# A change to a kernel

A Trainium2 kernel in raw Bass. Each change is traced through the code before it is run; then its result is given, and at the end why.

## The kernel

This version passes the check below. Parts that the changes do not touch are left out, as marked.

~~~python
from contextlib import ExitStack
import concourse.bass as bass
from concourse import mybir
P = 128
ALU = mybir.AluOpType
ACT = mybir.ActivationFunctionType
AX = mybir.AxisListType
F32 = mybir.dt.float32
BF16 = mybir.dt.bfloat16
I32 = mybir.dt.int32
I16 = mybir.dt.int16
BIG = 1.0e38
EPS = 1e-5
def at_least(eng, semaphore, value):
    if isinstance(value, int) and value <= 0:
        return
    eng.wait_ge(semaphore, value)
def at_least_apart(eng, semaphore, value, passed):
    at_least(eng, semaphore, value)
    if not isinstance(value, int):
        eng.sem_inc(passed, 1)
class Chain:
    def __init__(self, eng, semaphore, per_step=0):
        self.eng, self.semaphore, self.per_step = eng, semaphore, per_step
        self.base, self.n = 0, 0
    def start(self, step):
        self.base, self.n = step * self.per_step, 0
    def inc(self, ins):
        self.n += 1
        ins.then_inc(self.semaphore, 1)
    def wait(self):
        at_least(self.eng, self.semaphore, self.base + self.n)
    def link(self, ins):
        self.inc(ins)
        self.wait()
    def end(self):
        assert self.n == self.per_step
def pipeline(eng, steps, unroll, stages):
    for step in range(steps + max(lag for lag, _ in stages)):
        for lag, stage in stages:
            if 0 <= step - lag < steps:
                stage((step - lag) // unroll, (step - lag) % unroll)
def gnn_kernel(nc, x, src, dst, edge_attr, W1, b1, W2, b2, W1a, b1a, g1a, be1a, W2a, b2a,
               W1b, b1b, g1b, be1b, W2b, b2b, out):
    N, C = x.shape
    E = src.shape[0]
    HID = W1a.shape[1]
    assert C == 64 and HID == 128
    J = 4
    BLK = P * J
    STEP = 2 * BLK
    CHUNK_BITS = (4 * BLK).bit_length() - 1
    assert 4 * BLK == 1 << CHUNK_BITS
    CO = 2048
# ... lines 55 to 62 stand in the diff
    NI = 100
    FULL_NI = N // P
    REST = N - FULL_NI * P
    NP = P * NI
# ... lines 67 to 73 stand in the diff
    assert LAST_BLK == NBLK - 1 and TAIL % J == 0 and TAIL > 0
    NB = 10
    NSTEP = NI // NB
    NS = 5
# ... lines 78 to 84 left out
    same_max = dram("same_max", (EP,), BF16)
    same_sum = dram("same_sum", (EP,), BF16)
    recv_table = dram("recv_table", (NP, C))
    send_table = dram("send_table", (NP, C))
    recv_edges = dram("recv_edges", (EP, C))
    max_edges = dram("max_edges", (EP, C))
# ... lines 91 to 95 left out
    stack = ExitStack()
    with stack:
        def tensor(scope, name, shape, dt=F32):
            return scope.enter_context(nc.sbuf_tensor(name, shape, dt))
        def banks(scope, name, shape, dt=F32):
            return scope.enter_context(nc.psum_tensor(name, shape, dt))
        def sem(name):
            phase_sems.append(nc.alloc_semaphore(name))
            return phase_sems[-1]
# ... lines 105 to 109 left out
        nodes = tensor(stack, "nodes", [P, NI, C])
        ident = tensor(stack, "ident", [P, P])
# ... lines 112 to 130 stand in the diff
            for i in range(NB):
                chain.inc(nc.vector.bn_stats(stats[:, i, :], nodes[:, bass.ds(k * NB + i, 1), :].rearrange("p a c -> p (a c)")))
            chain.wait()
# ... lines 134 to 156 left out
        with ExitStack() as s1:
# ... lines 158 to 165 left out
            first_all = tensor(s1, "first_all", [P, NGRP])
# ... lines 167 to 178 stand in the diff
            group_f = tensor(s1, "group_f", [P, NI])
            group_idx = tensor(s1, "group_idx", [P, NI], I32)
# ... lines 181 to 183 left out
            shift_one = tensor(s1, "shift_one", [P, P])
# ... lines 185 to 195 stand in the diff
            b1_all = tensor(s1, "b1_all", [P, C])
            stats = tensor(s1, "stats", [P, NB, 6])
            small = tensor(s1, "small", [P, 8, NB])
            normed = tensor(s1, "normed", [P, 2, NB, C])
            normed_t = tensor(s1, "normed_t", [P, 2, NB // 2, P])
            ps_t = banks(s1, "ps_t", [P, 8, P])
# ... lines 202 to 208 stand in the diff
            masks_made, masks_out = sem("masks_made"), sem("masks_out")
# ... lines 210 to 216 stand in the diff
            last_padded, shifts, starts_shifted = sem("last_padded"), sem("shifts"), sem("starts_shifted")
            floor_made, floor_out = sem("floor_made"), [sem(f"floor_out{i}") for i in range(2)]
            idx_made = sem("idx_made")
            scattered, mid_gathered, mid_out = sem("scattered"), sem("mid_gathered"), sem("mid_out")
# ... lines 221 to 228 left out
            filled, fill_known = sem("filled"), sem("fill_known")
# ... lines 230 to 232 left out
            def _(sp):
# ... lines 234 to 251 left out
                def fill(r, s):
                    at_least(sp, floor_out[s], 16 * r)
                    if not (isinstance(r, int) and r == 0):
                        sp.sem_inc(filled, 1)
                    sp.dma_start(floor_v[:, bass.ds(r * 2 + s, 1), :].rearrange("p n c -> p (n c)"), floor_tile[:, :]).then_inc(floor_out[s], 16)
                pipeline(sp, FILLS, 2, [(0, fill)])
                for s in range(2):
                    sp.wait_ge(floor_out[s], 16 * (FILLS // 2))
                    sp.sem_inc(filled, 1)
                sp.wait_ge(masks_made, 2)
                sp.dma_start(same_sum.rearrange("(p c) -> p c", c=CO), m01[:, :]).then_inc(masks_out, 16)
# ... lines 263 to 286 stand in the diff
                nc.gpsimd.affine_select(out=shift_one[:, :], in_=shift_one[:, :], compare_op=ALU.not_equal, fill=1.0, base=-1,
                                        pattern=[[-1, P]], channel_multiplier=1).then_inc(shifts, 1)
                nc.gpsimd.affine_select(out=shift_wrap[:, :], in_=shift_wrap[:, :], compare_op=ALU.not_equal, fill=1.0, base=P - 1,
                                        pattern=[[-1, P]], channel_multiplier=1).then_inc(shifts, 1)
                pool.wait_ge(groups_out, 16)
                for k in range(SSTEP):
                    pool.wait_ge(group_found, k + 1)
                    at_least(pool, start_made, k - SLOTS + 1)
                    for i in range(NS):
                        col = k * NS + i
                        pool.indirect_dma_start(out=entries[:, k % SLOTS, i, :], out_offset=None, in_=dst_groups,
                                                in_offset=bass.IndirectOffsetOnAxis(ap=group_idx[:, col:col + 1], axis=0)
                                                ).then_inc(entries_in[k % SLOTS], 16)
                pool.wait_ge(idx_made, 1)
                pool.wait_ge(fill_known, 1)
                pool.wait_ge(recv_made, NSTEP)
                for h in range(NI // 2):
# ... lines 304 to 320 stand in the diff
                    mm = nc.tensor.transpose(ps_first[0:1, h, at:at + NCO], firsts[:, g:g + 1], ident[0:NCO, 0:NCO])
                mm.then_inc(firsts_turned, 1)
                pe.wait_ge(row_made, 2)
                for h in range(2):
                    mm = nc.tensor.matmul(ps_first[:, h, 0:NGRP // 2], ones_row[:, :], first_row[:, h * (NGRP // 2):(h + 1) * (NGRP // 2)],
# ... lines 326 to 335 left out
                def product(r, s):
# ... lines 337 to 340 left out
                    for i in range(NB):
                        h = (i % 2) * C
                        mm = nc.tensor.matmul(ps_ab[:, i % 2, i // 2, :], normed_t[h:h + C, s, i // 2, :], w_ab[h:h + C, :], start=True, stop=True)
                    mm.then_inc(ab_made, 1)
                pipeline(pe, NSTEP, 2, [(0, turn), (0, product)])
                pe.wait_ge(start_made, SSTEP)
                pe.wait_ge(last_padded, 1)
# ... lines 348 to 374 stand in the diff
                    at_least(act, signs_summed, NS * k)
# ... lines 376 to 404 left out
                act.dma_start(send_table.rearrange("(i p) c -> p i c", p=P), send_sb[:, :, :]).then_inc(tables_out, 16)
                act.wait_ge(tables_out, 32)
            @block.vector
            def _(dve):
                once = Chain(dve, sem("dve_once"))
                nc.vector.memset(prev_last[:, :], -1).then_inc(dst_padded, 1)
                nc.vector.memset(edge_dst[96:NCO, E - FULL_CO * CO:CO], PAD_DST).then_inc(dst_padded, 1)
                nc.vector.memset(floor_tile[:, :], -BIG).then_inc(floor_made, 1)
                nc.vector.memset(ones_row[:, :], 1.0).then_inc(row_made, 1)
                nc.vector.memset(start_f[:, NI:NI + 1], float(E)).then_inc(last_padded, 1)
                dve.wait_ge(nodes_numbered, 1)
                once.inc(nc.vector.tensor_copy(node_f[:, :], node_i[:, :]))
                nc.vector.tensor_scalar(node_m[:, :], node_i[:, :], 0.5, None, ALU.subtract).then_inc(firsts_ready, 1)
# ... lines 418 to 460 left out
                def add_bias(r, s):
# ... lines 462 to 465 left out
                    nc.vector.tensor_tensor(recv_sb[:, bass.ds(k * NB, NB), :].rearrange("p (q h) c -> p q h c", h=2),
                                            ps_ab[:, :, 0:NB // 2, 0:C].rearrange("p h q c -> p q h c"),
                                            b1_all[:, :].unsqueeze(1).unsqueeze(1).broadcast_to([P, NB // 2, 2, C]), ALU.add).then_inc(recv_made, 1)
                dve.wait_ge(w_in, 16 * 5)
                nc.vector.tensor_tensor(w_ab[:, 0:C], w_ab[:, 0:C], w_ab[:, C:2 * C], ALU.subtract).then_inc(w_made, 1)
# ... lines 471 to 659 stand in the diff
            small = tensor(s3, "small3", [P, 8, NB])
            normed = tensor(s3, "normed3", [P, 2, NB, C])
# ... lines 662 to 664 left out
            idx_copied, mid_in, max_used, var_made, dev_made, normed_made, relu_made, kept = (
                sem(n) for n in ("idx_copied3", "mid_in3", "max_used", "var_made3", "dev_made3", "normed_made3", "relu_made3", "kept"))
            pool_passed, dve_passed = sem("pool_passed3"), sem("dve_passed3")
            block = s3.enter_context(nc.Block())
# ... lines 669 to 675 stand in the diff
                    at_least(sp, relu_made, k + 1)
                    sp.dma_start(table_v[:, bass.ds(k * NB, NB), :], table_rows[:, s, :, :]).then_inc(table_out[s], 16)
# ... lines 678 to 693 left out
            def _(act):
                def step(r, s):
# ... lines 696 to 700 left out
                    nc.scalar.activation(table_rows[:, s, :, :], normed[:, s, :, :], ACT.Relu).then_inc(relu_made, 1)
                    nc.scalar.activation(norm_deg[:, bass.ds(k * NB, NB), 0:C], normed[:, s, :, :], ACT.Relu).then_inc(kept, 1)
# ... lines 703 to 718 stand in the diff
                                                            b2_all[:, :].unsqueeze(1).broadcast_to([P, NB, C]), ALU.add))
                    join_chain.link(nc.vector.tensor_tensor(with_mid[:, :, :], with_mid[:, :, :],
# ... lines 721 to 731 left out
        with ExitStack() as s4:
# ... lines 733 to 767 left out
            def _(sp):
# ... lines 769 to 795 left out
                for q in range(U // 4):
                    sp.wait_ge(stored[q], 16 * (NBLK // U))
            @block.gpsimd
            def _(pool):
                def gather(r, s):
                    k = r * U + s
# ... lines 802 to 808 stand in the diff
# ... lines 809 to 844 left out
                def copy(r, s):
                    k = r * U + s
                    at_least(act, turned, k + 1)
                    nc.scalar.copy(pairs_t[:, s % 2, :], ps_pairs[s % 2][:, :]).then_inc(copied, 1)
# ... lines 849 to 905 left out
        with ExitStack() as s5:
            U = 12
            R = 3
            HR = 4
            JS = CHUNK // P
            HALF = CHUNK // 2
# ... lines 912 to 964 left out
                def turn_back(r, s, h):
                    k = r * U + s
                    if h == 0:
                        at_least(pe, sum_done, 2 * (k + 1))
                    at_least(pe, rows_made, 2 * k + h - 1)
                    for j in range(JS // 2):
                        mm = nc.tensor.transpose(ps_back[h][:, j * P:(j + 1) * P], total[:, s % 2, h * (JS // 2) + j::JS], ident[:, :])
                    mm.then_inc(back_turned, 1)
# ... lines 973 to 983 left out
                def rows_out(r, s, h):
                    k = r * U + s
                    at_least(act, back_turned, 2 * k + h + 1)
                    if h == 0:
                        at_least(act, stored[s % R], 16 * (r * (U // R) + s // R))
                    nc.scalar.copy(rows[:, s % R, h * HALF:(h + 1) * HALF], ps_back[h][:, :]).then_inc(rows_made, 1)
# ... lines 990 to 1009 left out
        with ExitStack() as s6:
            NC = 5
# ... lines 1012 to 1023 left out
            result = tensor(s6, "result", [P, Q, NC, C])
# ... lines 1025 to 1159 left out
~~~

## The check

Each version is built for the chip and then run in the instruction-level simulator with its race detector on. The run must end, and the outputs must be finite and agree with the reference within bounds. A version can fail by a data race, a semaphore race, a deadlock, NaN or inf, wrong values, a read of memory that it has not written, or a refusal by the build. The simulator fills memory that was never written with NaN and refuses most reads of bytes that still belong to an earlier tile.

## Change 1, to the kernel above

~~~diff
--- before.py
+++ after.py
@@ -55,8 +55,15 @@
     NCO = -(-E // CO)
     EP = NCO * CO
     NBLK = EP // BLK
-    HB = NBLK // 2
-    MID = HB * BLK
+    EQ = EP // 4
+    QB = EQ // BLK
+    W = 32
+    JQ = BLK // W
+    BANDS = C // W
+    SRC_BITS = 5
+    assert QB * BLK * 4 == EP and W == 1 << SRC_BITS and JQ == 16 and BANDS == 2
+    IPP = EP // P
+    IDX_A = IPP // W
     GRP = 256
     NGRP = EP // GRP
     PAD_DST = 2 ** 15 - 1
@@ -67,7 +74,7 @@
     NODE_EVERY = 4
     NI_PAD = NBLK // NODE_EVERY
     assert NI <= NI_PAD
-    assert FULL_NI < NI <= 128 and REST > 0 and NBLK % 8 == 0 and HB % 4 == 0
+    assert FULL_NI < NI <= 128 and REST > 0 and NBLK % 8 == 0 and QB % 4 == 0 and IPP % W == 0
     FULL_CO = E // CO
     LAST_BLK = E // BLK
     TAIL = E - LAST_BLK * BLK
@@ -112,19 +119,20 @@
         end_idx = tensor(stack, "end_idx", [P, NI], I32)
         end_row = tensor(stack, "end_row", [P, NI], I32)
         has_edge = tensor(stack, "has_edge", [P, NI])
-        spans_mid = tensor(stack, "spans_mid", [P, NI])
+        spans_mid = tensor(stack, "spans_mid", [P, 3, NI])
         chunks_needed = tensor(stack, "chunks_needed", [1, NI], I32)
-        mids = tensor(stack, "mids", [P, 2], I32)
-        sel2 = tensor(stack, "sel2", [2, P], BF16)
         hid2 = tensor(stack, "hid2", [P, NI * P])
         recv_sb, send_sb = (hid2[:, h * NI * C:(h + 1) * NI * C].rearrange("p (i c) -> p i c", c=C) for h in range(2))
         node_sums = tensor(stack, "node_sums", [P, NI * HID])
         sum_in = node_sums[:, :].rearrange("p (i c) -> p i c", c=HID)
         norm_deg = node_sums[:, 0:NI_PAD * (C + 1)].rearrange("p (i c) -> p i c", c=C + 1)
         src_at = NI_PAD * (C + 1)
-        src_cols = node_sums[:, src_at:src_at + NBLK * J].bitcast(I32).rearrange("p (k j) -> p k j", j=J)
+        KH = NBLK // W
+        src_cols = node_sums[:, src_at:src_at + NBLK * J].bitcast(I32).rearrange("p (k j a) -> p k j a", j=J, a=W)
         spare_at = src_at + NBLK * J
-        assert NI * P >= 2 * NI * C and NI * HID >= spare_at + 4 * BLK + CO + NI
+        src_quarters = node_sums[:, spare_at:spare_at + IPP].bitcast(I32).rearrange("p (b a) -> p b a", a=W)
+        floor_at = spare_at + IPP
+        assert NI * P >= 2 * NI * C and NI * HID >= floor_at + CO + NI and KH * W == NBLK and KH * P == IPP
         def norm_step(chain, k, stats, small, var_made, dev_made, made, result):
             dve = chain.eng
             chain.start(k)
@@ -167,12 +175,14 @@
             ones_row = tensor(s1, "ones_row", [1, P])
             node_i = tensor(s1, "node_i", [P, NI], I32)
             node_f = tensor(s1, "node_f", [P, NI])
-            src_rows = tensor(s1, "src_rows", [P, 4, BLK], I32)
-            src_rows_f = node_sums[:, spare_at:spare_at + 4 * BLK].rearrange("p (g c) -> p g c", c=BLK)
-            floor_tile = node_sums[:, spare_at + 4 * BLK:spare_at + 4 * BLK + CO]
+            mids = tensor(s1, "mids", [P, 3, 2], I32)
+            mid_idx = tensor(s1, "mid_idx", [P, 1], I32)
+            src_rows = tensor(s1, "src_rows", [P, KH, P], I32)
+            quarter_rows = node_sums[:, 0:IPP].bitcast(I32)
+            floor_tile = node_sums[:, floor_at:floor_at + CO]
             smaller = tensor(s1, "smaller", [P, NS, GRP], BF16)
             signs = tensor(s1, "signs", [P, NS, NGRP], BF16)
-            node_m = node_sums[:, spare_at + 4 * BLK + CO:spare_at + 4 * BLK + CO + NI]
+            node_m = node_sums[:, floor_at + CO:floor_at + CO + NI]
             sign_sum = tensor(s1, "sign_sum", [P, NI])
             clamped = tensor(s1, "clamped", [P, NS])
             count = tensor(s1, "count", [P, NS])
@@ -185,11 +195,10 @@
             shift_wrap = tensor(s1, "shift_wrap", [P, P])
             column_end = tensor(s1, "column_end", [1, NI])
             column_end_i = tensor(s1, "column_end_i", [1, NI], I32)
-            end_piece, over_mid = tensor(s1, "end_piece", [1, NI]), tensor(s1, "over_mid", [1, NI])
             fills_needed = tensor(s1, "fills_needed", [1, NI // 2], I32)
             degree, skip, last_edge, spans = (tensor(s1, n, [P, NI]) for n in ("degree", "skip", "last_edge", "spans"))
-            second = tensor(s1, "second", [P, NI])
-            mids_f = tensor(s1, "mids_f", [P, 2])
+            edge_i, in_band, in_row = (tensor(s1, n, [P, NI], I32) for n in ("edge_i", "in_band", "in_row"))
+            mids_f = tensor(s1, "mids_f", [P, 3, 2])
             start_idx = tensor(s1, "start_idx", [P, NI], I32)
             mid_row = tensor(s1, "mid_row", [P, C])
             w_ab = tensor(s1, "w_ab", [P, 2 * C])
@@ -202,7 +211,6 @@
             ps_ab = banks(s1, "ps_ab", [P, 2, 8, P])
             ps_first = banks(s1, "ps_first", [P, 2, 512])
             ps_shifted = ps_first[:, 0, 0:NI]
-            ps_src = ps_first[:, 1, :].rearrange("p (j q) -> p j q", j=J)
             HALF_CO = CO // GRP // 2
             consts = sem("consts")
             dst_in, src_in, x_in, w_in, mid_in = (sem(n) for n in ("dst_in", "src_in", "x_in", "w_in", "mid_in"))
@@ -210,7 +218,7 @@
             dst16_made, groups_out = sem("dst16_made"), sem("groups_out")
             firsts_made, firsts_turned, row_made, firsts_spread = (
                 sem(n) for n in ("firsts_made", "firsts_turned", "row_made", "firsts_spread"))
-            src_f_made, src_turned, src_made = (sem(n) for n in ("src_f_made", "src_turned", "src_made"))
+            src_made = sem("src_made")
             nodes_numbered, firsts_ready, signs_summed = sem("nodes_numbered"), sem("firsts_ready"), sem("signs_summed")
             group_found, entries_in = sem("group_found"), [sem(f"entries_in{i}") for i in range(SLOTS)]
             start_made = sem("start_made")
@@ -263,24 +271,20 @@
                 sp.dma_start(same_max.rearrange("(p c) -> p c", c=CO), mbig[:, :]).then_inc(masks_out, 16)
                 sp.wait_ge(mid_gathered, 16)
                 sp.wait_ge(scattered, 16 * NI)
-                sp.dma_start(recv_edges[1:2, :], mid_row[0:1, :]).then_inc(mid_out, 16)
+                sp.dma_start(recv_edges.rearrange("(q e) c -> q e c", q=4)[1:4, 0, :], mid_row[0:3, :]).then_inc(mid_out, 16)
                 sp.wait_ge(mid_out, 16)
                 sp.wait_ge(masks_out, 32)
             @block.gpsimd
             def _(pool):
                 nc.gpsimd.iota(node_i[:, :], [[P, NI]], base=0, channel_multiplier=1).then_inc(nodes_numbered, 1)
                 nc.gpsimd.memset(nodes[:, FULL_NI:NI, :], 0.0).then_inc(nodes_padded, 1)
-                nc.gpsimd.memset(src_rows[:, 3, :], 0).then_inc(src_padded, 1)
+                nc.gpsimd.memset(src_rows[:, KH - 1, :], 0).then_inc(src_padded, 1)
+                nc.gpsimd.memset(quarter_rows[3 * W:P, E - (P - 1) * IPP:IPP], 0).then_inc(src_padded, 1)
+                nc.gpsimd.memset(mid_idx[:, :], 0).then_inc(src_padded, 1)
                 nc.gpsimd.memset(ident[:, :], 0.0).then_inc(consts, 1)
-                nc.gpsimd.memset(sel2[:, :], 1.0).then_inc(consts, 1)
-                pool.wait_ge(consts, 2)
+                pool.wait_ge(consts, 1)
                 nc.gpsimd.affine_select(out=ident[:, :], in_=ident[:, :], compare_op=ALU.not_equal, fill=1.0, base=0,
                                         pattern=[[-1, P]], channel_multiplier=1).then_inc(consts, 1)
-                nc.gpsimd.affine_select(out=sel2[:, :], in_=sel2[:, :], compare_op=ALU.is_ge, fill=0.0, base=0,
-                                        pattern=[[1, P]], channel_multiplier=-C).then_inc(consts, 1)
-                pool.wait_ge(consts, 4)
-                nc.gpsimd.affine_select(out=sel2[:, :], in_=sel2[:, :], compare_op=ALU.is_ge, fill=0.0, base=C - 1,
-                                        pattern=[[-1, P]], channel_multiplier=C).then_inc(consts, 1)
                 nc.gpsimd.memset(shift_one[:, :], 0.0).then_inc(shifts, 1)
                 nc.gpsimd.memset(shift_wrap[:, :], 0.0).then_inc(shifts, 1)
                 pool.wait_ge(shifts, 2)
@@ -304,17 +308,17 @@
                     needed = pool.value_load(fills_needed[0:1, h:h + 1], min_val=1, max_val=FILLS)
                     pool.wait_ge(filled, needed)
                     pool.sem_inc(pool_passed, 1)
-                    for i in (h, h + NI // 2):
+                    for i in (2 * h, 2 * h + 1):
                         pool.indirect_dma_start(out=recv_edges, out_offset=bass.IndirectOffsetOnAxis(ap=start_idx[:, i:i + 1], axis=0),
                                                 in_=recv_sb[:, i, :], in_offset=None,
                                                 bounds_check=EP - 1, oob_is_err=False).then_inc(scattered, 16)
                 pool.wait_ge(tables_out, 32)
-                pool.wait_ge(mid_in, 16)
+                pool.wait_ge(mid_in, 64)
                 pool.indirect_dma_start(out=mid_row[:, :], out_offset=None, in_=recv_table,
-                                        in_offset=bass.IndirectOffsetOnAxis(ap=mids[:, 1:2], axis=0)).then_inc(mid_gathered, 16)
+                                        in_offset=bass.IndirectOffsetOnAxis(ap=mid_idx[:, 0:1], axis=0)).then_inc(mid_gathered, 16)
             @block.tensor
             def _(pe):
-                pe.wait_ge(consts, 3)
+                pe.wait_ge(consts, 2)
                 pe.wait_ge(firsts_made, 1)
                 for g in range(CO // GRP):
                     h, at = g // HALF_CO, g % HALF_CO * NCO
@@ -348,27 +352,26 @@
                 pe.wait_ge(shifts, 4)
                 nc.tensor.matmul(ps_shifted, shift_one[:, :], start_f[:, 0:NI], start=True, stop=False)
                 nc.tensor.matmul(ps_shifted, shift_wrap[:, :], start_f[:, 1:NI + 1], start=False, stop=True).then_inc(starts_shifted, 1)
-                for g in range(4):
-                    rows = min(P, NBLK - g * P)
-                    pe.wait_ge(src_f_made, g + 1)
-                    at_least(pe, src_made, g)
-                    for j in range(J):
-                        mm = nc.tensor.transpose(ps_src[:, j, 0:rows], src_rows_f[0:rows, g, j::J], ident[0:rows, 0:rows])
-                    mm.then_inc(src_turned, 1)
             @block.scalar
             def _(act):
-                act.dma_start(mids[:, :], dst[MID - 1:MID + 1].partition_broadcast(P)).then_inc(mid_in, 16)
+                for b in range(3):
+                    at = (b + 1) * EQ
+                    act.dma_start(mids[:, b, :], dst[at - 1:at + 1].partition_broadcast(P)).then_inc(mid_in, 16)
+                act.wait_ge(src_padded, 3)
+                with nc.allow_non_contiguous_dma(reason="one element per partition"):
+                    act.dma_start(mid_idx[0:3, :], dst[1:3 * EQ + 1].rearrange("(b e) -> b e", b=3)[:, EQ - 1:EQ]).then_inc(mid_in, 16)
                 for h in range(2):
                     act.dma_start(w_ab[h * C:(h + 1) * C, 0:C], W1[0:C, :]).then_inc(w_in, 16)
                     act.dma_start(w_ab[h * C:(h + 1) * C, C:2 * C], W1[C:2 * C, :]).then_inc(w_in, 16)
                 act.dma_start(b1_all[:, :], b1.partition_broadcast(P)).then_inc(w_in, 16)
-                act.wait_ge(src_padded, 1)
-                for g in range(4):
-                    rows = min(P, LAST_BLK - g * P)
-                    act.dma_start(src_rows[0:rows, g, :],
-                                  src[g * P * BLK:(g * P + rows) * BLK].rearrange("(p c) -> p c", c=BLK)).then_inc(src_in, 16)
-                act.dma_start(src_rows[LAST_BLK - 3 * P:NBLK - 3 * P, 3, 0:TAIL],
-                              src[LAST_BLK * BLK:E].rearrange("(p c) -> p c", p=1)).then_inc(src_in, 16)
+                src_v = src[0:(KH - 1) * W * BLK].rearrange("(k a q f) -> q a k f", a=W, q=4, f=P)
+                last_v = src[(KH - 1) * W * BLK:LAST_BLK * BLK].rearrange("(a q f) -> q a f", q=4, f=P)
+                for q in range(4):
+                    act.dma_start(src_rows[q * W:(q + 1) * W, 0:KH - 1, :], src_v[q]).then_inc(src_in, 16)
+                    act.dma_start(src_rows[q * W:q * W + W - 1, KH - 1, :], last_v[q]).then_inc(src_in, 16)
+                act.dma_start(src_rows[W - 1:W, KH - 1, 0:TAIL], src[LAST_BLK * BLK:E].rearrange("(p c) -> p c", p=1)).then_inc(src_in, 16)
+                act.dma_start(quarter_rows[0:P - 1, :], src[0:(P - 1) * IPP].rearrange("(p c) -> p c", c=IPP)).then_inc(src_in, 16)
+                act.dma_start(quarter_rows[P - 1:P, 0:E - (P - 1) * IPP], src[(P - 1) * IPP:E].rearrange("(p c) -> p c", p=1)).then_inc(src_in, 16)
                 act.wait_ge(firsts_ready, 2)
                 def sum_signs(r, s):
                     k = r * SLOTS + s
@@ -471,189 +474,185 @@
                 pipeline(dve, SSTEP, SLOTS, [(0, find_group), (3, find_start), (1, norm), (4, add_bias)])
                 dve.wait_ge(masks_made, 1)
                 nc.vector.tensor_scalar(mbig[:, :], m01[:, :], 2 * BIG, -BIG, ALU.mult, ALU.add).then_inc(masks_made, 1)
+                dve.wait_ge(src_in, 16 * 11)
+                nc.vector.transpose(src_quarters.rearrange("p b a -> p (b a)").bitcast(F32), quarter_rows[:, :].bitcast(F32)).then_inc(src_made, 1)
+                for k in range(KH):
+                    nc.vector.transpose(src_cols[:, k, :, :].bitcast(F32),
+                                        src_rows[:, k, :].bitcast(F32).rearrange("p (w j) -> p j w", j=J)).then_inc(src_made, 1)
                 def to_row(result, edges, add):
-                    once.link(nc.vector.tensor_scalar(second[:, :], edges, MID - 0.5, float(1 - 2 * MID), ALU.is_gt, ALU.mult))
-                    if add is not None:
-                        once.link(nc.vector.tensor_tensor(second[:, :], second[:, :], add[:, :], ALU.add))
-                    once.link(nc.vector.scalar_tensor_tensor(out=result[:, :], in0=edges, scalar=2.0, in1=second[:, :],
-                                                             op0=ALU.mult, op1=ALU.add))
+                    once.link(nc.vector.tensor_copy(edge_i[:, :], edges))
+                    once.inc(nc.vector.tensor_scalar(in_band[:, :], edge_i[:, :], W - 1, 4, ALU.bitwise_and, ALU.logical_shift_left))
+                    once.link(nc.vector.tensor_scalar(in_row[:, :], edge_i[:, :], SRC_BITS, JQ - 1, ALU.logical_shift_right, ALU.bitwise_and))
+                    once.link(nc.vector.tensor_tensor(in_band[:, :], in_band[:, :], in_row[:, :], ALU.add))
+                    once.link(nc.vector.tensor_scalar(edge_i[:, :], edge_i[:, :], 9, 9, ALU.logical_shift_right, ALU.logical_shift_left))
+                    if add is None:
+                        once.link(nc.vector.tensor_tensor(result, edge_i[:, :], in_band[:, :], ALU.add))
+                    else:
+                        once.link(nc.vector.tensor_tensor(in_row[:, :], edge_i[:, :], in_band[:, :], ALU.add))
+                        nc.vector.tensor_tensor(result, in_row[:, :], add[:, :], ALU.add).then_inc(idx_made, 1)
                 dve.wait_ge(start_made, SSTEP)
                 dve.wait_ge(last_padded, 1)
                 once.link(nc.vector.tensor_scalar(column_end[:, :], start_f[0:1, 1:NI + 1], -1.0, 0.0, ALU.add, ALU.max))
-                once.link(nc.vector.tensor_scalar(over_mid[:, :], column_end[:, :], MID - 0.5, None, ALU.is_gt))
-                once.link(nc.vector.scalar_tensor_tensor(out=end_piece[:, :], in0=over_mid[:, :], scalar=(1.0 - 2 * MID) / 2,
-                                                         in1=column_end[:, :], op0=ALU.mult, op1=ALU.add))
-                once.link(nc.vector.tensor_scalar(column_end_i[:, :], end_piece[:, :], 2.0, None, ALU.mult))
+                once.link(nc.vector.tensor_copy(column_end_i[:, :], column_end[:, :]))
                 once.link(nc.vector.tensor_scalar(column_end_i[:, :], column_end_i[:, :], PIECE_BITS, None, ALU.logical_shift_right))
-                once.link(nc.vector.tensor_scalar(end_piece[:, :], column_end_i[:, :], 1, None, ALU.add))
-                once.link(nc.vector.scalar_tensor_tensor(out=over_mid[:, :], in0=start_f[0:1, 0:NI], scalar=MID - 0.5,
-                                                         in1=over_mid[:, :], op0=ALU.is_lt, op1=ALU.mult))
-                once.link(nc.vector.scalar_tensor_tensor(out=end_piece[:, :], in0=over_mid[:, :], scalar=float(FILLS),
-                                                         in1=end_piece[:, :], op0=ALU.mult, op1=ALU.max))
-                nc.vector.tensor_tensor(fills_needed[:, :], end_piece[:, 0:NI // 2], end_piece[:, NI // 2:NI], ALU.max).then_inc(fill_known, 1)
+                nc.vector.tensor_scalar(fills_needed[:, :], column_end_i[:, 1::2], 1, None, ALU.add).then_inc(fill_known, 1)
                 dve.wait_ge(starts_shifted, 1)
                 once.link(nc.vector.tensor_copy(next_start[:, :], ps_shifted))
                 once.link(nc.vector.tensor_tensor(degree[:, :], next_start[:, :], start_f[:, 0:NI], ALU.subtract))
                 once.link(nc.vector.tensor_scalar(has_edge[:, :], degree[:, :], 0.5, None, ALU.is_gt))
                 once.link(nc.vector.tensor_scalar(skip[:, :], has_edge[:, :], -OUT_OF_RANGE, OUT_OF_RANGE, ALU.mult, ALU.add))
-                to_row(skip, start_f[:, 0:NI], skip)
-                nc.vector.tensor_copy(start_idx[:, :], skip[:, :]).then_inc(idx_made, 1)
+                to_row(start_idx[:, :], start_f[:, 0:NI], skip)
+                dve.wait_ge(src_made, 1 + KH)
                 nc.vector.tensor_copy(norm_deg[:, 0:NI, C], degree[:, :])
                 nc.vector.memset(norm_deg[:, NI:NI_PAD, :], 0.0)
                 once.link(nc.vector.tensor_scalar(last_edge[:, :], next_start[:, :], -1.0, 0.0, ALU.add, ALU.max))
                 nc.vector.tensor_copy(end_idx[:, :], last_edge[:, :])
-                to_row(last_edge, last_edge[:, :], None)
-                nc.vector.tensor_copy(end_row[:, :], last_edge[:, :])
+                dve.wait_ge(idx_made, 1)
+                to_row(end_row[:, :], last_edge[:, :], None)
                 once.link(nc.vector.tensor_copy(column_end_i[:, :], column_end[:, :]))
                 once.link(nc.vector.tensor_scalar(column_end_i[:, :], column_end_i[:, :], CHUNK_BITS, None, ALU.logical_shift_right))
                 once.link(nc.vector.tensor_scalar(chunks_needed[:, :], column_end_i[:, :], 1, None, ALU.add))
-                dve.wait_ge(mid_in, 16)
-                once.link(nc.vector.tensor_copy(mids_f[:, :], mids[:, :]))
-                once.link(nc.vector.tensor_scalar(spans[:, :], node_f[:, :], mids_f[:, 0:1], None, ALU.is_equal))
-                once.link(nc.vector.scalar_tensor_tensor(out=spans[:, :], in0=node_f[:, :], scalar=mids_f[:, 1:2],
-                                                         in1=spans[:, :], op0=ALU.is_equal, op1=ALU.mult))
-                nc.vector.tensor_scalar(spans_mid[:, :], spans[:, :], BIG, -BIG, ALU.mult, ALU.add)
-                dve.wait_ge(src_in, 16 * 5)
-                for g in range(4):
-                    nc.vector.tensor_copy(src_rows_f[:, g, :], src_rows[:, g, :]).then_inc(src_f_made, 1)
-                for g in range(4):
-                    rows = min(P, NBLK - g * P)
-                    dve.wait_ge(src_turned, g + 1)
-                    nc.vector.tensor_copy(src_cols[:, g * P:g * P + rows, :],
-                                          ps_src[:, :, 0:rows].rearrange("p j b -> p b j")).then_inc(src_made, 1)
+                dve.wait_ge(mid_in, 64)
+                once.link(nc.vector.tensor_copy(mids_f[:, :, :], mids[:, :, :]))
+                for b in range(3):
+                    once.link(nc.vector.tensor_scalar(spans[:, :], node_f[:, :], mids_f[:, b, 0:1], None, ALU.is_equal))
+                    once.link(nc.vector.scalar_tensor_tensor(out=spans[:, :], in0=node_f[:, :], scalar=mids_f[:, b, 1:2],
+                                                             in1=spans[:, :], op0=ALU.is_equal, op1=ALU.mult))
+                    once.link(nc.vector.tensor_scalar(spans_mid[:, b, :], spans[:, :], BIG, -BIG, ALU.mult, ALU.add))
         end_phase()
         with ExitStack() as s2:
             U = 4
-            recv_in = tensor(s2, "recv_in", [P, U, J, 2 * C])
-            mask_in = tensor(s2, "mask_in", [2, U, BLK], BF16)
-            send_in = tensor(s2, "send_in", [P, U, J, 2, C])
-            mask = tensor(s2, "mask", [P, 2, BLK])
-            filled = tensor(s2, "filled", [P, 2, BLK])
-            joined = tensor(s2, "joined", [P, 2, BLK])
-            hidden = tensor(s2, "hidden", [P, 2, BLK])
-            maxima = tensor(s2, "maxima", [P, 2, BLK])
-            max_rows = tensor(s2, "max_rows", [P, U, J * 2 * C])
-            w2_twice = tensor(s2, "w2_twice", [P, P])
-            ps_recv = [banks(s2, f"ps_recv{b}", [P, BLK]) for b in range(2)]
-            ps_send = [banks(s2, f"ps_send{b}", [P, BLK]) for b in range(2)]
-            ps_mask = banks(s2, "ps_mask", [P, BLK])
-            ps_msg = banks(s2, "ps_msg", [P, BLK])
-            ps_back = [banks(s2, f"ps_back{b}", [P, J, P]) for b in range(2)]
-            loaded = [sem(f"loaded{i}") for i in range(U)]
+            M = 3
+            TILE = JQ * C
+            def parts(at, n):
+                return hid2[:, at * TILE:(at + n) * TILE].rearrange("p (u f) -> p u f", u=n)
+            recv_in, send_in, max_rows = parts(0, U), parts(U, U), parts(2 * U, U)
+            assert NI * P >= 3 * U * TILE
+            mask = tensor(s2, "mask", [P, U, BLK], BF16)
+            recv_t = tensor(s2, "recv_t", [P, BANDS, BLK])
+            send_t = tensor(s2, "send_t", [P, BANDS, BLK])
+            filled = tensor(s2, "filled", [P, 2, BANDS, BLK])
+            joined = tensor(s2, "joined", [P, 2, BANDS, BLK])
+            hidden = tensor(s2, "hidden", [P, 2, BANDS, BLK])
+            maxima = tensor(s2, "maxima", [P, 2, BANDS, BLK])
+            w2_quarters = tensor(s2, "w2_quarters", [P, BANDS, BANDS, P])
+            ps_msg = [banks(s2, f"ps_msg{b}", [P, BANDS, BLK]) for b in range(M)]
+            recv_got = [sem(f"recv_got{i}") for i in range(U)]
+            mask_got = [sem(f"mask_got{i}") for i in range(U)]
             gathered = [sem(f"gathered{i}") for i in range(U)]
             stored = [sem(f"stored{i}") for i in range(U)]
-            (recv_turned, mask_spread, mask_copied, send_turned, fill_done, join_done, hidden_done, msg_done, max_done,
-             back_turned, rows_made, w2_clear, w2_in) = (
-                sem(n) for n in ("recv_turned", "mask_spread", "mask_copied", "send_turned", "fill_done", "join_done",
-                                     "hidden_done", "msg_done", "max_done", "back_turned", "rows_made", "w2_clear", "w2_in"))
+            (recv_turned, send_turned, fill_done, join_done, hidden_done, msg_done, max_done, rows_made, w2_clear, w2_in) = (
+                sem(n) for n in ("recv_turned", "send_turned", "fill_done", "join_done", "hidden_done", "msg_done", "max_done",
+                                 "rows_made", "w2_clear", "w2_in"))
             fill_start = sem("fill_start")
-            pool_passed, dve_passed = sem("pool_passed2"), sem("dve_passed2")
             block = s2.enter_context(nc.Block())
+            def by_row(tile):
+                return tile.rearrange("p (j b w) -> p b j w", b=BANDS, w=W)
+            def by_band(tile):
+                return tile.rearrange("p b (j w) -> p b j w", w=W)
             @block.sync
             def _(sp):
-                recv_v = recv_edges.rearrange("(k p j t) c -> p k (j t c)", p=P, j=J, t=2)
-                max_v = max_edges.rearrange("(k p j t) c -> p k (j t c)", p=P, j=J, t=2)
-                mask_v = same_max.rearrange("(t k c) -> t k c", t=2, k=HB)
+                recv_v = recv_edges.rearrange("(q k p j) c -> q k p (j c)", q=4, p=W, j=JQ)
+                max_v = max_edges.rearrange("(q k p j) c -> q k p (j c)", q=4, p=W, j=JQ)
+                mask_v = same_max.rearrange("(q k c) -> q k c", q=4, c=BLK)
                 sp.wait_ge(w2_clear, 1)
-                for h in range(2):
-                    sp.dma_start(w2_twice[h * C:(h + 1) * C, h * C:(h + 1) * C], W2).then_inc(w2_in, 16)
+                for q in range(4):
+                    for b in range(BANDS):
+                        sp.dma_start(w2_quarters[q * W:(q + 1) * W, b, :, q * W:(q + 1) * W],
+                                     W2[b * W:(b + 1) * W, :].rearrange("c (d e) -> c d e", e=W)).then_inc(w2_in, 16)
                 def load(r, s):
                     k = r * U + s
                     at_least(sp, recv_turned, k - U + 1)
-                    sp.dma_start(recv_in[:, s, :, :].rearrange("p j c -> p (j c)"), recv_v[:, bass.ds(k, 1), :].rearrange("p a f -> p (a f)")).then_inc(loaded[s], 16)
-                    at_least(sp, mask_spread, k - U + 1)
-                    sp.dma_start(mask_in[:, s, :], mask_v[:, bass.ds(k, 1), :].rearrange("t a c -> t (a c)")).then_inc(loaded[s], 16)
+                    for q in range(4):
+                        sp.dma_start(recv_in[q * W:(q + 1) * W, s, :], recv_v[q, k]).then_inc(recv_got[s], 16)
+                    at_least(sp, max_done, 2 * (k - U + 1))
+                    for q in range(4):
+                        sp.dma_start(mask[q * W:(q + 1) * W, s, :], mask_v[q, k].partition_broadcast(W)).then_inc(mask_got[s], 16)
                 def store(r, s):
                     k = r * U + s
                     at_least(sp, rows_made, k + 1)
-                    sp.dma_start(max_v[:, bass.ds(k, 1), :].rearrange("p a f -> p (a f)"), max_rows[:, s, :]).then_inc(stored[s], 16)
-                pipeline(sp, HB, U, [(0, load), (3, store)])
+                    for q in range(4):
+                        sp.dma_start(max_v[q, k], max_rows[q * W:(q + 1) * W, s, :]).then_inc(stored[s], 16)
+                pipeline(sp, QB, U, [(3, store), (0, load)])
                 for s in range(U):
-                    sp.wait_ge(stored[s], 16 * (HB // U))
+                    sp.wait_ge(stored[s], 64 * (QB // U))
             @block.gpsimd
             def _(pool):
-                nc.gpsimd.memset(w2_twice[:, :], 0.0).then_inc(w2_clear, 1)
+                nc.gpsimd.memset(w2_quarters[:, :, :, :], 0.0).then_inc(w2_clear, 1)
                 def gather(r, s):
                     k = r * U + s
-                    at_least_apart(pool, send_turned, k - U + 1, pool_passed)
-                    for t in range(2):
-                        for j in range(J):
-                            pool.indirect_dma_start(out=send_in[:, s, j, t, :], out_offset=None, in_=send_table,
-                                                    in_offset=bass.IndirectOffsetOnAxis(ap=src_cols[:, t * HB + k, j:j + 1], axis=0)
-                                                    ).then_inc(gathered[s], 16)
-                pipeline(pool, HB, U, [(0, gather)])
+                    at_least(pool, send_turned, k - U + 1)
+                    for j in range(JQ):
+                        m = k * JQ + j
+                        pool.indirect_dma_start(out=send_in[:, s, j * C:(j + 1) * C], out_offset=None, in_=send_table,
+                                                in_offset=bass.IndirectOffsetOnAxis(ap=src_quarters[:, m % IDX_A, m // IDX_A:m // IDX_A + 1], axis=0)
+                                                ).then_inc(gathered[s], 16)
+                pipeline(pool, QB, U, [(0, gather)])
             @block.tensor
             def _(pe):
                 def message(r, s):
                     k = r * U + s
                     at_least(pe, hidden_done, k + 1)
-                    at_least(pe, max_done, k)
-                    nc.tensor.matmul(ps_msg[:, :], w2_twice[:, :], hidden[:, s % 2, :], start=True, stop=True).then_inc(msg_done, 1)
-                def turn_back(r, s):
-                    k = r * U + s
-                    if k == HB - 1:
-                        at_least(pe, max_done, k + 1)
-                    at_least(pe, rows_made, k - 1)
-                    for j in range(J):
-                        mm = nc.tensor.transpose(ps_back[s % 2][:, j, :], maxima[:, s % 2, j::J], ident[:, :])
-                    mm.then_inc(back_turned, 1)
-                def turn_in(r, s):
-                    k = r * U + s
-                    at_least(pe, loaded[s], 32 * (r + 1))
-                    for j in range(J):
-                        mm = nc.tensor.transpose(ps_recv[s % 2][:, j::J], recv_in[:, s, j, :], ident[:, :])
-                    mm.then_inc(recv_turned, 1)
-                    nc.tensor.matmul(ps_mask[:, :], sel2[:, :], mask_in[:, s, :], start=True, stop=True).then_inc(mask_spread, 1)
-                    at_least(pe, gathered[s], 16 * 2 * J * (r + 1))
-                    for j in range(J):
-                        mm = nc.tensor.transpose(ps_send[s % 2][:, j::J], send_in[:, s, j, :, :].rearrange("p t c -> p (t c)"), ident[:, :])
-                    mm.then_inc(send_turned, 1)
-                pe.wait_ge(w2_in, 32)
-                pipeline(pe, HB, U, [(1, message), (2, turn_back), (0, turn_in)])
+                    at_least(pe, max_done, 2 * (k - M + 1))
+                    for d in range(BANDS):
+                        for b in range(BANDS):
+                            mm = nc.tensor.matmul(ps_msg[k % M][:, d, :], w2_quarters[:, b, d, :], hidden[:, s % 2, b, :],
+                                                  start=b == 0, stop=b == BANDS - 1)
+                    mm.then_inc(msg_done, 1)
+                pe.wait_ge(w2_in, 16 * 8)
+                pipeline(pe, QB, U, [(0, message)])
             @block.scalar
             def _(act):
-                def copy_mask(r, s):
-                    k = r * U + s
-                    at_least(act, mask_spread, k + 1)
-                    nc.scalar.copy(mask[:, s % 2, :], ps_mask[:, :]).then_inc(mask_copied, 1)
-                def rows_out(r, s):
-                    k = r * U + s
-                    at_least(act, back_turned, k + 1)
-                    at_least(act, stored[s], 16 * r)
-                    nc.scalar.copy(max_rows[:, s, :], ps_back[s % 2][:, :, :].rearrange("p j q -> p (j q)")).then_inc(rows_made, 1)
                 def relu(r, s):
                     k = r * U + s
                     at_least(act, join_done, k + 1)
-                    nc.scalar.activation(hidden[:, s % 2, :], joined[:, s % 2, :], ACT.Relu).then_inc(hidden_done, 1)
-                pipeline(act, HB, U, [(2, copy_mask), (4, rows_out), (2, relu)])
+                    at_least(act, msg_done, k - 1)
+                    nc.scalar.activation(hidden[:, s % 2, :, :], joined[:, s % 2, :, :], ACT.Relu).then_inc(hidden_done, 1)
+                pipeline(act, QB, U, [(0, relu)])
             @block.vector
             def _(dve):
-                nc.vector.memset(filled[:, 1, BLK - 1:BLK], -BIG).then_inc(fill_start, 1)
-                nc.vector.memset(maxima[:, 1, BLK - 1:BLK], -BIG).then_inc(fill_start, 1)
-                dve.wait_ge(fill_start, 2)
+                for b in range(BANDS):
+                    nc.vector.memset(filled[:, 1, b, BLK - 1:BLK], -BIG).then_inc(fill_start, 1)
+                    nc.vector.memset(maxima[:, 1, b, BLK - 1:BLK], -BIG).then_inc(fill_start, 1)
+                dve.wait_ge(fill_start, 2 * BANDS)
+                def fill(r, s):
+                    k = r * U + s
+                    at_least(dve, recv_got[s], 64 * (r + 1))
+                    at_least(dve, fill_done, 2 * k)
+                    nc.vector.transpose(by_band(recv_t[:, :, :]), by_row(recv_in[:, s, :])).then_inc(recv_turned, 1)
+                    at_least(dve, mask_got[s], 64 * (r + 1))
+                    at_least(dve, recv_turned, k + 1)
+                    at_least(dve, join_done, k - 1)
+                    for b in range(BANDS):
+                        nc.vector.tensor_tensor_scan(filled[:, s % 2, b, :], mask[:, s, :], recv_t[:, b, :],
+                                                     filled[:, 1 - s % 2, b, BLK - 1:BLK], ALU.min, ALU.max).then_inc(fill_done, 1)
+                def join(r, s):
+                    k = r * U + s
+                    at_least(dve, gathered[s], 16 * JQ * (r + 1))
+                    at_least(dve, join_done, k)
+                    nc.vector.transpose(by_band(send_t[:, :, :]), by_row(send_in[:, s, :])).then_inc(send_turned, 1)
+                    at_least(dve, fill_done, 2 * (k + 1))
+                    at_least(dve, send_turned, k + 1)
+                    at_least(dve, hidden_done, k - 1)
+                    nc.vector.tensor_tensor(joined[:, s % 2, :, :], filled[:, s % 2, :, :], send_t[:, :, :], ALU.add).then_inc(join_done, 1)
                 def maximum(r, s):
                     k = r * U + s
                     at_least(dve, msg_done, k + 1)
-                    at_least(dve, max_done, k)
-                    nc.vector.tensor_tensor_scan(maxima[:, s % 2, :], mask[:, s % 2, :], ps_msg[:, :],
-                                                 maxima[:, 1 - s % 2, BLK - 1:BLK], ALU.min, ALU.max).then_inc(max_done, 1)
-                def fill(r, s):
-                    k = r * U + s
-                    at_least(dve, mask_copied, k + 1)
-                    at_least(dve, fill_done, k)
-                    nc.vector.tensor_tensor_scan(filled[:, s % 2, :], mask[:, s % 2, :], ps_recv[s % 2][:, :],
-                                                 filled[:, 1 - s % 2, BLK - 1:BLK], ALU.min, ALU.max).then_inc(fill_done, 1)
-                def join(r, s):
-                    k = r * U + s
-                    at_least(dve, send_turned, k + 1)
-                    at_least(dve, fill_done, k + 1)
-                    nc.vector.tensor_tensor(joined[:, s % 2, :], filled[:, s % 2, :], ps_send[s % 2][:, :], ALU.add).then_inc(join_done, 1)
-                pipeline(dve, HB, U, [(1, maximum), (0, fill), (0, join)])
+                    at_least(dve, rows_made, k - 1)
+                    for b in range(BANDS):
+                        nc.vector.tensor_tensor_scan(maxima[:, s % 2, b, :], mask[:, s, :], ps_msg[k % M][:, b, :],
+                                                     maxima[:, 1 - s % 2, b, BLK - 1:BLK], ALU.min, ALU.max).then_inc(max_done, 1)
+                    at_least(dve, max_done, 2 * (k + 1))
+                    at_least(dve, stored[s], 64 * r)
+                    nc.vector.transpose(max_rows[:, s, :].rearrange("p (j b w) -> p j b w", b=BANDS, w=W),
+                                        maxima[:, s % 2, :, :].rearrange("p b (j w) -> p j b w", w=W)).then_inc(rows_made, 1)
+                pipeline(dve, QB, U, [(0, fill), (0, join), (1, maximum)])
         end_phase()
         with ExitStack() as s3:
             max_in = tensor(s3, "max_in", [P, 2, NB, C])
             node_idx = tensor(s3, "node_idx", [P, 2, NB], I32)
-            mid_max = tensor(s3, "mid_max", [P, C])
+            mid_max = tensor(s3, "mid_max", [P, 3, C])
+            at_mid = tensor(s3, "at_mid", [P, 2, NB, C])
             b2_all = tensor(s3, "b2_all", [P, C])
             with_mid = tensor(s3, "with_mid", [P, NB, C])
             stats = tensor(s3, "stats3", [P, NB, 6])
@@ -669,7 +668,9 @@
             @block.sync
             def _(sp):
                 table_v = norm_table.rearrange("(i p) c -> p i c", p=P)
-                sp.dma_start(mid_max[:, :], max_edges[2 * (MID - 1):2 * MID - 1, :].rearrange("a c -> (a c)").partition_broadcast(P)).then_inc(mid_in, 16)
+                for b in range(3):
+                    last = (b + 1) * EQ - 1
+                    sp.dma_start(mid_max[:, b, :], max_edges[last:last + 1, :].rearrange("a c -> (a c)").partition_broadcast(P)).then_inc(mid_in, 16)
                 sp.dma_start(b2_all[:, :], b2.partition_broadcast(P)).then_inc(mid_in, 16)
                 def store(r, s):
                     k = r * 2 + s
@@ -703,16 +704,21 @@
                 pipeline(act, NSTEP, 2, [(0, step)])
             @block.vector
             def _(dve):
-                dve.wait_ge(mid_in, 32)
-                join_chain = Chain(dve, sem("join_chain"), 4)
+                dve.wait_ge(mid_in, 64)
+                join_chain = Chain(dve, sem("join_chain"), 8)
                 norm_chain = Chain(dve, sem("norm_chain3"), NORM_LINKS)
                 def step(r, s):
                     k = r * 2 + s
                     cols = bass.ds(k * NB, NB)
+                    join_chain.start(k)
+                    for b in range(3):
+                        part = with_mid[:, :, :] if b == 0 else at_mid[:, b - 1, :, :]
+                        join_chain.inc(nc.vector.tensor_tensor(part, mid_max[:, b, :].unsqueeze(1).broadcast_to([P, NB, C]),
+                                                               spans_mid[:, b, cols].unsqueeze(2).broadcast_to([P, NB, C]), ALU.add))
+                    join_chain.wait()
+                    for b in range(2):
+                        join_chain.link(nc.vector.tensor_tensor(with_mid[:, :, :], with_mid[:, :, :], at_mid[:, b, :, :], ALU.max))
                     at_least(dve, max_got[s], 16 * NB * (r + 1))
-                    join_chain.start(k)
-                    join_chain.link(nc.vector.tensor_tensor(with_mid[:, :, :], mid_max[:, :].unsqueeze(1).broadcast_to([P, NB, C]),
-                                                            spans_mid[:, cols].unsqueeze(2).broadcast_to([P, NB, C]), ALU.add))
                     nc.vector.tensor_tensor(with_mid[:, :, :], max_in[:, s, :, :], with_mid[:, :, :], ALU.max).then_inc(max_used, 1)
                     at_least(dve, max_used, k + 1)
                     join_chain.link(nc.vector.tensor_tensor(with_mid[:, :, :], with_mid[:, :, :],
@@ -802,7 +808,7 @@
                     at_least_apart(pool, turned, k - U + 1, pool_passed)
                     for j in range(J):
                         pool.indirect_dma_start(out=pairs[:, s, j, 0:C], out_offset=None, in_=norm_table,
-                                                in_offset=bass.IndirectOffsetOnAxis(ap=src_cols[:, k, j:j + 1], axis=0)
+                                                in_offset=bass.IndirectOffsetOnAxis(ap=src_cols[:, k // W, j, k % W:k % W + 1], axis=0)
                                                 ).then_inc(gathered[s], 16)
                 pipeline(pool, NBLK, U, [(0, gather)])
             @block.tensor
~~~

### Trace

1. Hunks in order.
- Constants: `HB`, `MID` give way to `EQ`, `QB`, `W`=32, `JQ`=16, `BANDS`=2, `IPP`, `IDX_A`; assert changed.
- Persistent tiles: `spans_mid` [P,3,NI]; `sel2` dropped; `src_cols` becomes `p k j a`; `src_quarters`, `floor_at` in `node_sums`.
- Phase 1 tiles: `mids`, `mid_idx`, `src_rows` [P,KH,P], `quarter_rows`, `edge_i`, `in_band`, `in_row`; `ps_src`, `src_f_made`, `src_turned` dropped.
- SP writes three mid rows; Pool does three `src_padded` memsets, `consts` total 2, scatter pairs (2h, 2h+1), `mid_in` 64.
- PE transposes of src removed; ACT loads rewritten.
- DVE: transposes, integer `to_row`, `fills_needed`, three spans. Phase 2 rewritten on four quarters, with `recv_in`, `send_in`, `max_rows` in `hid2` and three `ps_msg`.
- Phase 3: `mid_max` [P,3,C], `at_mid`, chain of 8. Phase 4: new `src_cols` index.

2. Sizes. E is not printed. `NI <= NI_PAD` gives NBLK ≥ 400 and `KH * W == NBLK` asks a multiple of 32. With 416: 6760+1664+1664+2048+100 = 12236 ≤ 12800; 448 needs 13012. The steps use NBLK=416, EQ=53248, QB=104, IPP=1664, IDX_A=52, KH=13. `3*U*TILE` = 12288 ≤ 12800. The tail load `src_rows[W-1:W, KH-1, 0:TAIL]` needs TAIL ≤ 128; TAIL is not printed.

3. Phase 1 counts. `src_in`: 8+1+2 = 11 DMAs, wait `16 * 11`. `mid_in`: 3+1 DMAs, both waiters use 64. `src_padded`: three memsets, ACT waits 3 before the `mid_idx`, `src_rows` and `quarter_rows` loads. `consts`: memset plus select, PE waits 2. `src_made`: 1+13, waited as `1 + KH`. The removed PE block took only waits that guarded `ps_src` and `src_rows_f`.

4. Is every source byte written before the transposes? `src_rows[:,0:12]` comes from `src_v[q]`; `[:,12]` is zeroed, then 31 rows per quarter and the tail are loaded (blocks 384 to 414 are 31 blocks). `quarter_rows`: partitions 0 to 126 are loaded whole, 127 is loaded up to E−127·1664 and zeroed beyond by the memset on 96:128. Nothing is left unwritten. `mid_idx` is zero on partitions 3 to 127, so the gather reads row 0 there.

5. `quarter_rows` overlaps `norm_deg` (columns 0 to 1663). Can the `degree` copy overwrite it early? `dve.wait_ge(src_made, 1 + KH)` stands directly before it.

6. Index layouts. The Trainium skill, "VectorE: DVE Perf Modes", states that the DVE transpose turns 32×32 blocks independently, not 128×128. `src_rows[32q+a,k,f]` = src[(32k+a)·512+128q+f], f=4w+j. So `src_cols[32q+w,k,j,a]` = src[block·512+4(32q+w)+j], the earlier meaning, read as `[k // W, j, k % W]`. `src_quarters[32q+w,b,a]` = src[q·EQ+1664a+32b+w]. Block k, slot j wants q·EQ+32m+w, m=16k+j: m=0 gives (0,0), m=800 gives b=20, a=15, m=1663 gives b=51, a=31. All match. Whether the fp32 view of small integers and the strided operands are accepted, the Trainium skill does not say.

7. `to_row`: row = (e>>9<<9) + (e&31)·16 + ((e>>5)&15). `recv_v` puts row 16p+j on partition 32q+p; the transpose puts it at column 32j+p, the edge offset, which is also the order of `mask`. Edge q·EQ maps to row q·EQ (mid write); edge q·EQ−1 maps to offset 31·16+15 = 511, the row `last`. `mid_idx[b]` = dst[1+b·EQ+EQ−1] = dst[(b+1)·EQ]. Each read-after-write is linked; `once.inc` on `in_band` is covered by the next `link`; `in_row` is reused only after `dve.wait_ge(idx_made, 1)`. Values stay below 2^24.

8. `fills_needed[h]` = (last edge of column 2h+1 >> PIECE_BITS)+1. Starts rise with the column, and rows stay inside their 512-block, so the pair 2h, 2h+1 is covered if a piece holds whole blocks; `PIECE_BITS` and `floor_v` are left out. The unlinked read of `column_end_i` precedes its rewrite by many linked DVE instructions whose completions are waited on.

9. Phase 2 buffers, block k.
- `recv_in[s]`: load waits `recv_turned` ≥ k−3 (k=4: 1, k=103: 100). `mask[s]`: `max_done` ≥ 2(k−3), both scans of k−4, which follow its fills.
- `recv_t`: `fill_done` ≥ 2k, which also covers the carried column of `filled`. `filled[s%2]`: `join_done` ≥ k−1.
- `send_in[s]`: `send_turned` ≥ k−3. `send_t`: `join_done` ≥ k. `joined`: `hidden_done` ≥ k−1. `hidden`: `msg_done` ≥ k−1.
- `maxima`: carried column covered by `max_done` ≥ 2k, waited in `maximum(k−1)`; overwrite by `rows_made` ≥ k−1. `max_rows[s]`: `stored[s]` ≥ 64r.
Each reuse has its line.

10. PSUM. Three tiles of two banks use 6 of 8. PE writes `ps_msg[k % 3]` after `max_done` ≥ 2(k−2), the scans of k−3; k=50 writes tile 2 while DVE may read tile 1. Each d has its own bank and opens with `start` at b=0. `w2_quarters[32q+c,b,d,32q+e]` = W2[32b+c,32d+e] on a zeroed tile, eight DMAs, wait `16 * 8`; the product is right per quarter.

11. Shared semaphores. The Trainium skill, "DMA: Bandwidth & Descriptors", warns that DMAs in flight on one semaphore can fill a count early. Waits are 64(r+1), 64(r+1), 256(r+1) and 64r, each the full batch. The next batch on a slot issues only after `recv_turned`, `max_done`, `send_turned` or `rows_made`, all raised after that wait. The final wait is 64·26.

12. A cycle? SP step t runs store(t−3), then load(t); DVE step t runs fill(t), join(t), maximum(t−1). store(t−3) needs maximum(t−3), in DVE step t−2, which needs loads up to t−2, already issued. maximum(k) needs store(k−4), at SP step k−1, which needs only maximum(k−4). join(k) needs relu(k−2); message(k) needs maximum(k−3). Every edge points backwards, and steps 104 to 106 drain the stores.

13. `hid2` reuse: its phase 1 readers finish under `act.wait_ge(tables_out, 32)` and `sp.wait_ge(scattered, 16 * NI)`, before `end_phase()`. Phase 2 tiles add about 46 KiB beside some 130 KiB of persistent ones.

14. Phase 3. Chain: the old 4 lost one link, leaving 3; 3 `inc` + 2 `link` + 3 = 8. `mid_in` 3+1 DMAs = 64. `at_mid` is written, waited, then read. A node that spans no boundary gets −BIG plus a finite value, still finite. The last reader of `with_mid` in the previous step is partly left out.

15. No fault follows from the printed lines: counts, layouts and reuse waits all close. The riskiest new access is the overwrite of `quarter_rows` through `norm_deg`, closed by `dve.wait_ge(src_made, 1 + KH)`. What stays open is unprinted, among it E and TAIL, `PIECE_BITS` and `floor_v`, the last reader of `with_mid`, and acceptance of the strided and bitcast DVE transposes. The forecast is a pass.

Verdict before the run: it passes the check (chance of passing: 66 in 100).

### Result

The version failed with a data race.

~~~text
RaceCondition: Serialization hazard (Pool instruction with Q7 core 6 writing SBUF partitions 96-111 then Pool instruction with Q7 core 0 writing SBUF partitions 96-111): the earlier instruction is Pool instruction #8 and engine Pool is only synchronized with Pool instructions through #4 when the current instruction issues; two Q7 cores both reading, or both writing, the same 16 SBUF partitions at the same time can corrupt data and hang the Pool engine (seen on trn2 hardware). Make the Pool engine wait for the earlier instruction's completion before it issues the current one.
Earlier instruction:
I-232 :  PL Memset out=[dt.int32@src_rows_set+1536:[[1664, 128], [1, 128]]] mode=Const constant=0  update:S[src_padded]++1
Current instruction:
I-233 :  PL Memset out=[dt.int32@node_sums_set+1229972:[[12800, 32], [1, 492]]] mode=Const constant=0  update:S[src_padded]++1
~~~

## Trying a fix

The message pairs two neighbouring Pool memsets that the change added or rewrote. The earlier, #8, clears `src_rows[:, KH - 1, :]` on 128 partitions, so core 6 writes 96-111. The current one clears `quarter_rows[3 * W:P, ...]`, 32 partitions by 492 columns; its cores count from partition 96, so core 0 writes 96-111. No wait stands between them, and Pool is synchronized only through #4. The next memset, `mid_idx[:, :]`, starts at partition 0 again and would repeat the clash. A repair can either wait on both sides or keep each core on its own partitions. Starting the padding at partition 0 does the latter for both pairs in one line. Partitions 0 to 95 are free then: ACT loads `quarter_rows` only after `src_padded` reaches 3.

~~~diff
--- before.py
+++ after.py
@@ -280,5 +280,5 @@
                 nc.gpsimd.memset(nodes[:, FULL_NI:NI, :], 0.0).then_inc(nodes_padded, 1)
                 nc.gpsimd.memset(src_rows[:, KH - 1, :], 0).then_inc(src_padded, 1)
-                nc.gpsimd.memset(quarter_rows[3 * W:P, E - (P - 1) * IPP:IPP], 0).then_inc(src_padded, 1)
+                nc.gpsimd.memset(quarter_rows[:, E - (P - 1) * IPP:IPP], 0).then_inc(src_padded, 1)
                 nc.gpsimd.memset(mid_idx[:, :], 0).then_inc(src_padded, 1)
                 nc.gpsimd.memset(ident[:, :], 0.0).then_inc(consts, 1)
~~~

With every printed Pool memset and select starting at partition 0, core 6 alone writes 96-111, so neither pair of memsets can clash. The counts stay at three increments and no space is added. The loads rewrite the extra zeros on partitions 0 to 95 after the wait for 3. The remaining risk is a later fault that this early stop hid, in the strided transposes, the new phase 2 or a left-out line. Chance of passing: 73 in 100.

The patched version passed the check.

The pass confirms that the one changed line cures the reported fault and shows no second fault behind it; the patched version was not run on a chip. It adds no wait and gives up no part of the change: zeros on partitions 0 to 95 are simply rewritten by the loads. That the `mid_idx` memset would have clashed too is inferred, not run on its own.

## Why change 1 failed

The deciding rule comes from the message: two Q7 cores must not both write, or both read, the same 16 partitions at once, and here it fires although the tensors differ. The printed Pool memsets of the kernel before the change, `src_rows[:, 3, :]` among them, all start at partition 0, which gave each group of 16 partitions the same core in every one of them.

The Trainium skill, "GPSIMD Engine Reference", agrees that consecutive Pool instructions are no barrier between cores. The message reports corruption and hangs on trn2.

The trace in hindsight. Step 4 visited the faulty line only for coverage: "zeroed beyond by the memset on 96:128". Step 3 only counted it: "`src_padded`: three memsets". No step looked at its neighbours on the Pool queue.

The printed code showed the sign. `quarter_rows[3 * W:P, ...]` was the only printed Pool compute instruction that started away from partition 0, and no `pool.wait_ge` separated it from the 128-partition memsets on either side.

Step 15 was therefore false in "No fault follows from the printed lines" and ranked the wrong access as riskiest. The message confirms IPP=1664 and KH=13. The acceptance of the strided and bitcast DVE transposes, which steps 6 and 15 left open, is settled for this check by the pass of the patched version.

To carry over. When a change adds a GpSimd compute instruction or alters its partitions, compare the start partitions of its operands with those of the Pool compute instructions around it. Where two different cores would both write, or both read, the same 16 partitions, even in different tensors, the Pool engine must wait for the earlier instruction's completion before it issues the later one; where each group of 16 keeps its core, this rule asks for no wait.
